# A change to a kernel

A Trainium2 kernel in raw Bass. Each change is traced through the code before it is run; then its result is given, and at the end why.

## The inputs

The reference program's inputs, by name, type and shape:

~~~text
x: float32 [64, 64, 1024]
cond_512: float32 [64, 128]
L0_cond_weights: float32 [4, 64, 64, 3]
L0_cond_biases: float32 [4, 64]
L0_cond_mod_w: float32 [4, 64, 128]
L0_cond_mod_b: float32 [4, 64]
L1_cond_weights: float32 [4, 64, 64, 3]
L1_cond_biases: float32 [4, 64]
L1_cond_mod_w: float32 [4, 64, 128]
L1_cond_mod_b: float32 [4, 64]
L2_cond_weights: float32 [4, 64, 64, 3]
L2_cond_biases: float32 [4, 64]
L2_cond_mod_w: float32 [4, 64, 128]
L2_cond_mod_b: float32 [4, 64]
L3_cond_weights: float32 [4, 64, 64, 3]
L3_cond_biases: float32 [4, 64]
L3_cond_mod_w: float32 [4, 64, 128]
L3_cond_mod_b: float32 [4, 64]
~~~

## The kernel

This version passes the check below. Parts that the changes do not touch are left out, as marked.

~~~python
from contextlib import ExitStack
import numpy as np
import concourse.bass as bass
from concourse import mybir
F32 = mybir.dt.float32
F32R = mybir.dt.float32r
ALU = mybir.AluOpType
ACT = mybir.ActivationFunctionType
IDENT = ACT.Identity
NB, C, L, SD = 64, 64, 1024, 128
NBLK, NLAY, K = 4, 4, 3
NL = NBLK * NLAY
SCALE = 1.0 / float(np.sqrt(C * K ** 2))
EPS = 1e-8
M = L // 2
XW = M + 1
ZPAD = 2
GS = 8
NG = NB // GS
NR = 3
QS = 4
STEPS = [(p % NG, p // NG) for p in range(NG * NBLK)]
NS = len(STEPS)
NN = NS * GS
# ... lines 25 to 30 stand in the diff
TAP_SUMS, FIRST_TAP_SUMS = 21, 4
FIRST = 32
# ... lines 33 to 43 left out
NY, NO, NS_ = 8, 3, 8
# ... lines 45 to 48 left out
LT = {2: 0, 0: 1, 3: 2}
NT = 7
BLUR_E, BLUR_O, BLUR_M, BLUR_SUM = 6.0, 15.0, 20.0, 32.0
KS = 10
PAIR = 2 * (NT + 1) * C
EVEN, ODD, CORR, NONE = slice(1, 8, 2), slice(2, 8, 2), 0, 9
ZP, OP, VG, EP = 0, 2, 4, 6
# ... lines 56 to 76 left out
def build(nc, x, ends, pack, taps, w3in, small, sets, out):
    ctx = ExitStack()
    with ctx:
        def sb(name, shape, dt=F32):
            return ctx.enter_context(nc.sbuf_tensor(name, shape, dt))
        def sem(name):
            return ctx.enter_context(nc.semaphore(name))
        ps = ctx.enter_context(nc.psum_tensor("ps", [128, 8, 512], F32))
# ... lines 85 to 94 left out
        w1h = sb("w1h", [128, NW, 4, C], F32R)
        w1l = sb("w1l", [128, NW, 4, C], F32R)
        w1d = sb("w1d", [128, NW, 4, C], F32R)
# ... lines 98 to 104 left out
        zh = [sb(f"zh{i}", [128, M + 4], F32R) for i in range(2)]
        zl = [sb(f"zl{i}", [128, M + 4], F32R) for i in range(2)]
        w3q = sb("w3q", [128, 2, QS, C])
        w3h = sb("w3h", [128, 2, QS, C], F32R)
        w3l = sb("w3l", [128, QS, C], F32R)
        vf = sb("vf", [128, 3, QS, C])
        vh = sb("vh", [128, 3, QS, C], F32R)
        vl = sb("vl", [128, 2, QS, C], F32R)
        v4 = sb("v4", [128, QS, C])
        kp = sb("kp", [128, KS, 2, C])
        gf = sb("gf", [128, NT, 2, C])
        gh = sb("gh", [128, 3, 2, NT + 1, C], F32R)
        gl = sb("gl", [128, 3, 2, NT + 1, C], F32R)
# ... lines 118 to 124 left out
        warm = sb("warm", [128, GS])
        eps = sb("eps", [128, 1])
        wts = sb("wts", [C, 3, C])
        LC = NLAY * C
# ... lines 129 to 131 left out
        wsq = xcols(0, LC * K)[0:C].rearrange("p (l t c) -> p l t c", l=NLAY, t=K)
        wsum = wsq[:, :, 0, :]
        ssq = xcols(LC * K, LC)[0:C].rearrange("p (l b) -> p l b", l=NLAY)
        sall, dall, var, tmp = (xcols(LC * K + (1 + i) * LC, LC).rearrange("p (l b) -> p l b", l=NLAY) for i in range(4))
# ... lines 136 to 142 left out
        w1T = pk[:, :, OFF_W1T:OFF_W2].rearrange("p k (t c) -> p k t c", t=K)
        w2f = pk[:, :, OFF_W2:OFF_WT].rearrange("p k (j c) -> p k j c", j=4)
        wT2 = pk[:, :, OFF_WT:OFF_W1N].rearrange("p k (l t c) -> p k l t c", l=3, t=K)
        wT = wT2[0:C]
# ... lines 147 to 149 left out
        ot = pk[:, :, OT:OT + NO * C].rearrange("p k (j c) -> p k j c", j=NO)
        st_ = pk[:, :, ST:ST + NSET].rearrange("p k (j c) -> p k j c", j=NS_)
# ... lines 152 to 165 stand in the diff
        s_pack = [sem(f"s_pack{k}") for k in range(NBLK)]
        s_taps = [sem(f"s_taps{k}") for k in range(NBLK)]
# ... lines 168 to 179 left out
        def v_at(n):
            if n in V_LATE or n in V_LATE.values():
                return (V_LATE[n] + V_LEAD) // QS if n in V_LATE else None
            q, i = divmod(n + V_LEAD, QS)
            return q if i == 0 and 0 <= q < NQ else None
        def g_at(n):
            if n in G_LATE or n in G_LATE.values():
                return (G_LATE[n] + G_LEAD) // QS if n in G_LATE else None
            q, i = divmod(n + G_LEAD, QS)
            return q if i == 0 and 0 <= q < NQ else None
        def flat(a):
            return a.rearrange("p i t c -> p (i t c)")
        def own(a, h):
# ... lines 193 to 199 stand in the diff
                if i in EDGE_STEPS:
                    return k, EDGE_STEPS.index(i)
# ... lines 202 to 241 left out
        def _(sp):
# ... lines 243 to 254 left out
            def store(n):
                p, use = pair_of(n)
                st, k, b, sl = where(n)
                if k < NBLK - 1:
                    sp.wait_ge(s["xnew"], n + 1)
                else:
                    sp.wait_ge(s["oed"], b + 1)
                if n == NN - 1:
                    sp.wait_ge(s["xlast"], 1)
                    sp.dma_start(out[b, :, 0:M // 2], X[:, sl, 0:M // 2]).then_inc(s["olast"], 16)
                    sp.wait_ge(s["xlast"], 2)
                    sp.dma_start(out[b, :, M // 2:XW], X[:, sl, M // 2:XW]).then_inc(s_out[p], 16)
# ... lines 267 to 273 stand in the diff
                        if h % 2 == 0:
                            sp.dma_start(a[C:128, C:], a[0:C, 0:PAIR - C]).then_inc(s[name], 16)
# ... lines 276 to 280 left out
            sp.dma_start(pk[:, 0, OFF_W1T:OFF_W2], pack[0, :, OFF_W1T:OFF_W2]).then_inc(s["w1t"], 16)
            sp.dma_start(pk[0:C, 0, OFF_WT + K * C:OFF_W1N], taps[0, 0:C, K * C:OFF_W1N - OFF_WT]).then_inc(s["wa"], 16)
# ... lines 283 to 319 left out
        def _(pe):
            fl = ps[:, EP:EP + 2, :].rearrange("p k n -> p (k n)")
            def twice(at, n, a, b, first=True, last=True):
                for h in range(2):
                    m = pe.matmul(fl[h * C:(h + 1) * C, at:at + n], a, b, start=first, stop=last, skip_group_check=True)
                return m
            def setup(k, stage):
                if stage == STYLE:
# ... lines 328 to 332 left out
                    m.then_inc(s["Sp"], 1)
                elif stage == DEMOD:
                    pe.wait_ge(s["sq"], k + 1)
                    pe.wait_ge(s["ws"], k)
# ... lines 337 to 339 left out
                    m.then_inc(s["Dp"], 1)
                elif stage == BIAS_U:
                    pe.wait_ge(s["bv1"], k + 1)
                    pe.wait_ge(s["wts"], k + 1)
# ... lines 344 to 347 left out
                elif stage == BIAS_S:
# ... lines 349 to 351 left out
                    m = twice(4 * NB, NB, wts[:, LT[3], :], bv[:, 1, :])
                    m.then_inc(s["bp2"], 1)
            def first_style(l, bank):
                for h in range(2):
# ... lines 356 to 364 stand in the diff
            pe.wait_ge(s["c_small"], 16)
            first_style(2, ZP).then_inc(s["Sp2"], 1)
            idle_products(1)
            pe.wait_ge(s["wsq2"], 1)
            pe.wait_ge(s["sq2"], 1)
            for t in range(K):
                m = twice(512 + 2 * NB, NB, wsq[:, LT[2], t, :], ssq[:, 2, :], t == 0, t == K - 1)
            m.then_inc(s["Dp2"], 1)
            pe.wait_ge(s_pack[0], 16)
# ... lines 374 to 385 stand in the diff
                conv0_high(n)
                conv0_low(n)
            def conv0_high(n):
                k, o = where(n)[1], ps[:, ZP + n % 2, :]
                ah, al, h = w0h[:, k % NW], w0l[:, k % NW], xh[n % 3]
                pe.wait_ge(s["xhi"], n + 1)
                if n >= 2:
                    pe.wait_ge(s["zlo"], n - 1)
# ... lines 394 to 399 left out
            def conv0_low(n):
                k, o = where(n)[1], ps[:, ZP + n % 2, :]
                ah, l = w0h[:, k % NW], xl[n % 3]
                pe.wait_ge(s["xlo"], n + 1)
                for d in range(2):
                    m = add(o, ah[:, 2 * d:2 * d + 2, :], l[:, d:d + M], last=(d == 1))
                m.then_inc(s["conv0"], 1)
            def convg(n):
# ... lines 408 to 410 left out
                if n == NN - 1:
                    pe.wait_ge(s["zlo"], n + 1)
                    pe.wait_ge(s["xnew"], n - 1)
                    for part, name in ((0, "cglast"), (M // 2, "convg")):
                        for j, d in enumerate((1, 0, -1, -2)):
                            c, to = slice(ZPAD + d + part, ZPAD + d + part + M // 2), ps[:, EP if part else OP + b, part:part + M // 2]
                            add(to, h[:, 2 * j:2 * j + 2, :], zh[b][:, c], first=(j == 0))
                            add(to, h[:, 2 * j:2 * j + 2, :], zl[b][:, c])
                            m = add(to, l[:, 2 * j:2 * j + 2, :], zh[b][:, c], last=(j == 3))
                        m.then_inc(s[name], 1)
                    return
                pe.wait_ge(s["zlo"], n + 1)
# ... lines 423 to 429 stand in the diff
                    add(o, h[:, j:j + 2, :], zh[b][:, c], first=(j == 0))
                    add(o, h[:, j:j + 2, :], zl[b][:, c])
# ... lines 432 to 438 stand in the diff
            def v_products(q):
                k = STEPS[q * QS // GS][1]
                wh, wl, wd, wdl = w2h[:, k % NW], w2l[:, k % NW], w2d[:, k % NW], w2dl[:, k % NW]
                a = ps[:, VG, :].rearrange("p (o s c) -> p o s c", o=2, s=QS)
                b = ps[:, VG + 1, 0:QS * C].rearrange("p (s c) -> p s c", s=QS)
                left, right = slice(0, 2), slice(2, 4)
                pe.wait_ge(s["w2hi"], k + 1)
                if q >= 1:
                    pe.wait_ge(s["kev"], q)
                    pe.wait_ge(s["w3h"], q + 1)
                else:
                    pe.wait_ge(s["w3ha"], 1)
                if q == 1:
                    pe.wait_ge(s["kevd"], 1)
# ... lines 453 to 457 left out
                if q:
                    pe.wait_ge(s["w3l"], q + 1)
                else:
                    pe.wait_ge(s["w3la"], 1)
                add(a[:, 0], wh[:, left, :], w3l[:, :, :])
                add(a[:, 1], wh[:, right, :], w3l[:, :, :])
                if q == 0:
                    pe.wait_ge(s["w3l"], 1)
# ... lines 466 to 469 left out
            def k_products(q):
# ... lines 471 to 490 left out
            def edge(k, stage):
# ... lines 492 to 515 left out
                elif stage == 2:
                    pe.wait_ge(s["ye"], k + 1)
                    pe.wait_ge(s_sets[k], 16)
                    if k < NBLK - 1:
                        pe.wait_ge(s["sq"], k + 2)
# ... lines 521 to 525 left out
                else:
# ... lines 527 to 530 left out
                    mm(at(EP + 1, RIGHT, 1, top), ot[:, k, 0, :], se[:, S_R2, :], True, False)
                    mm(at(EP + 1, LEFT, 1, low), ot[:, k, 1, :], se[:, S_L, :], False, True)
# ... lines 533 to 559 stand in the diff
                if n == FIRST_BIAS_U:
                    setup(0, BIAS_U)
                k, stage = edge_at(n)
                if k is not None and stage < 3:
# ... lines 564 to 578 stand in the diff
            act.dma_start(pk[0:C, 0, OFF_WT:OFF_WT + K * C], taps[0, 0:C, 0:K * C]).then_inc(s["wa2"], 16)
            act.dma_start(pk[:, 0, OFF_W2:OFF_WT], pack[0, :, OFF_W2:OFF_WT]).then_inc(s["w2f"], 16)
            fl = ps[:, EP:EP + 2, :].rearrange("p k n -> p (k n)")
            def squares(k):
                act.activation(wsq[:, 0:3], wT[:, k], ACT.Square)
                act.activation(wsq[:, 3], w1T[0:C, k], ACT.Square).then_inc(s["wsq"], 1)
            def w2hi(k):
                if k >= NW:
                    act.wait_ge(s["V"], (k - NW + 1) * NB // QS)
                act.activation(w2h[:, k % NW], w2f[:, k], ACT.Copy)
                act.activation(w2d[0:C, k % NW, 0:K], w2f[0:C, k, 0:K], ACT.Copy)
                act.activation(w2d[C:128, k % NW], w2f[0:C, k], ACT.Copy).then_inc(s["w2hi"], 1)
            def w0hi(k):
                if k >= NW:
                    act.wait_ge(s["conv0"], (k - NW + 1) * NB)
                act.activation(w0h[:, k % NW], w0f[:, k], ACT.Copy).then_inc(s["w0hi"], 1)
            def w1hi(k):
                if k >= NW:
                    act.wait_ge(s["K"], (k - NW + 1) * NB // QS)
                act.activation(w1h[0:C, k % NW, 0:K], w1T[0:C, k], ACT.Copy)
                act.activation(w1h[C:128, k % NW, 1:K + 1], w1T[C:128, k], ACT.Copy)
                act.activation(w1d[:, k % NW, 0:K], w1T[:, k], ACT.Copy).then_inc(s["w1hi"], 1)
            def root(l, count, at=slice(0, NB)):
                act.wait_ge(s["rcp"], count)
                act.activation(dall[:, l, at], tmp[:, l, at], ACT.Sqrt).then_inc(s["sqrt"], 1)
            def setup(k, stage):
                if stage == SQUARES:
                    act.wait_ge(s_pack[k], 16)
                    act.wait_ge(s_taps[k], 16)
                    act.wait_ge(s["Dp"], k)
# ... lines 609 to 615 left out
            def xhi(n):
                st, k, b, sl = where(n)
                act.wait_ge(s["S0"], k + 1)
                if k == 0:
                    p, use = pair_of(n)
                    act.wait_ge(s_in[p], 16 * use)
                else:
                    act.wait_ge(s["eap"], applied(st))
                if n >= 3:
                    act.wait_ge(s["conv0"], n - 2)
                act.activation(xh[n % 3][:, 0:XW], X[:, sl, :], ACT.Copy, scale=tab["S0"][:, k, b:b + 1]) \
                    .then_inc(s["xhi"], 1)
            def zhi(n):
# ... lines 629 to 645 left out
            def w3hi(q):
                act.wait_ge(s["w3q"], q + 1)
                if q >= 1:
                    act.wait_ge(s["V"], q)
                act.activation(w3h[:, :, :, :], w3q[:, :, :, :], ACT.Copy).then_inc(s["w3h"], 1)
            def vfull(q):
                act.wait_ge(s["V"], q + 1)
                if q >= 1:
                    act.wait_ge(s["vl"], q)
                pv = ps[:, VG:VG + 2, :].rearrange("p k (o s c) -> p (k o) s c", s=QS, c=C)[:, 0:3]
                for j in range(QS):
                    st, k, b, sl_ = where(q * QS + j)
                    ins = act.activation(vf[:, :, j, :], pv[:, :, j, :], ACT.Copy, scale=tab["E1"][:, k, b:b + 1])
                ins.then_inc(s["vf"], 1)
            def vhi(q):
                act.wait_ge(s["vf"], q + 1)
                if q >= 1:
                    act.wait_ge(s["K"], q)
                act.activation(vh[:, 0:2, :, :], vf[:, 0:2, :, :], ACT.Copy).then_inc(s["vh"], 1)
                act.activation(vh[0:C, 2, :, :], vf[0:C, 2, :, :], ACT.Copy).then_inc(s["vh2"], 1)
            def evict(q, j, part):
                st, k, b, sl_ = where(q * QS + j)
                rows, i = slice(j // 2 * C, (j // 2 + 1) * C), j % 2
                got = ps[:, VG:VG + 2, :].rearrange("p k (r s c) -> p (k r) s c", r=2, c=C)
                of, to = ((slice(0, C), EVEN), (slice(C, 128), slice(CORR, 8, 2)))[part]
                return act.activation(kp[rows, to, i, :], got[of, :, j, :], ACT.Copy, scale=tab["T1s"][of, k, b:b + 1])
            def kev(q, part):
                if part == 0:
                    act.wait_ge(s["K"], q + 1)
                    act.wait_ge(s["t1s"], STEPS[q * QS // GS][1] + 1)
                    if QS * q >= FIRST:
                        act.wait_ge(s["rest"], 1)
                    act.wait_ge(s["fir"], q)
                for j in range(QS):
                    ins = evict(q, j, part)
                if part == 1:
                    ins.then_inc(s["kev"], 1)
            def ghi(q):
                act.wait_ge(s["fir"], q + 1)
                act.activation(gf[:, 0:NT:NT - 1], kp[:, 1:8:6], ACT.Copy).then_inc(s["gfe"], 1)
                act.wait_ge(s["gfe"], q)
                for h in (2 * q, 2 * q + 1):
                    act.wait_ge(s["convg"], 2 * max(h - 2, 0))
# ... lines 689 to 695 stand in the diff
                act.wait_ge(s["fir"], 1)
                rows, dst = own(gh, 1)
                act.activation(dst, gf[rows], ACT.Copy).then_inc(s["gsh"], 1)
            def glo_copy(i):
                act.wait_ge(s["glf"], i + 1)
                act.activation(gl[C:128, 0, i, 1:NT + 1, :], gl[0:C, 0, i, 0:NT, :].bitcast(F32), ACT.Copy) \
                    .then_inc(s[("gl0", "gl1")[i]], 1)
            first = slice(0, FIRST)
            act.wait_ge(s["warm"], 1)
            act.activation(warm[:, :], warm[:, :], ACT.Sqrt)
            act.wait_ge(s["c_small"], 16)
            act.wait_ge(s["Sp2"], 1)
            act.activation(ssq[:, 2, :], ps[0:C, ZP, 2 * NB:3 * NB], ACT.Square, bias=vec[0:C, 2:3]).then_inc(s["sq2"], 1)
# ... lines 709 to 731 stand in the diff
            act.activation(tab["S0"][:, 0, :], sall[:, 0, :], ACT.Copy).then_inc(s["S0"], 1)
            xhi(0)
            act.wait_ge(s["vfa"], 1)
            act.activation(vh[:, 0:2, :, :], vf[:, 0:2, :, :], ACT.Copy).then_inc(s["vh"], 1)
            act.wait_ge(s["vf"], 1)
            act.activation(vh[0:C, 2, :, :], vf[0:C, 2, :, :], ACT.Copy).then_inc(s["vh2"], 1)
            root(slice(0, NLAY), 2, first)
            w3hi(1)
# ... lines 740 to 769 stand in the diff
                if n + 3 < NN:
# ... lines 771 to 784 stand in the diff
                    vhi(v_at(n - 1))
                k, stages = setup_at(n - 1)
# ... lines 787 to 792 left out
                if n == FIRST_VAR:
                    act.wait_ge(s["Dp"], 1)
                    act.activation(var[:, :, FIRST:], fl[:, 512:512 + LC].rearrange("p (l b) -> p l b", b=NB)[:, :, FIRST:], IDENT,
                                   bias=eps[:, 0:1], scale=SCALE * SCALE).then_inc(s["var0"], 1)
# ... lines 797 to 801 left out
        def _(dve):
            chain, scaled = [0], [0]
            def link(ins):
                chain[0] += 1
                ins.then_inc(s["dve_set"], 1)
                dve.wait_ge(s["dve_set"], chain[0])
# ... lines 808 to 810 left out
            def recip(l, count, at=slice(0, NB)):
                if count > NPART:
                    dve.wait_ge(s["var"], count - NPART)
# ... lines 814 to 822 left out
            def setup(k, stage):
# ... lines 824 to 830 left out
                    dve.tensor_tensor(wsum, wsum, wsq[:, :, 2, :], ALU.add).then_inc(s["ws"], 1)
# ... lines 832 to 834 left out
                    dve.tensor_tensor(ssq, sall[0:C], sall[0:C], ALU.mult).then_inc(s["sq"], 1)
# ... lines 836 to 858 left out
                elif stage == SPLIT_W:
# ... lines 860 to 864 left out
                    for h in range(2):
                        ins = dve.tensor_tensor(w2dl[h * C:(h + 1) * C, k % NW], w2f[0:C, k, 0:2], w2h[0:C, k % NW, 0:2].bitcast(F32),
                                                ALU.subtract)
                    ins.then_inc(s["wl"], 1)
                elif stage == SPLIT_1:
                    dve.wait_ge(s["w1hi"], k + 1)
                    hi, own = w1h[:, k % NW].bitcast(F32), w1d[:, k % NW].bitcast(F32)
# ... lines 872 to 874 left out
                    dve.tensor_tensor(w1d[0:C, k % NW, 3], w1T[0:C, k, 2], own[0:C, 2], ALU.subtract).then_inc(s["w1l"], 1)
# ... lines 876 to 892 left out
            def xlo(n):
                st, k, b, sl = where(n)
                dve.wait_ge(s["xhi"], n + 1)
                dve.scalar_tensor_tensor(xl[n % 3][:, 0:XW], X[:, sl, :], tab["S0"][:, k, b:b + 1],
                                         xh[n % 3][:, 0:XW].bitcast(F32), ALU.mult, ALU.subtract).then_inc(s["xlo"], 1)
            def zlo(n):
                st, k, b, sl = where(n)
                dve.wait_ge(s["zhi"], n + 1)
                dve.scalar_tensor_tensor(zl[n % 2][:, ZPAD:ZPAD + M], ps[:, ZP + n % 2, :], tab["bx"][:, k, b:b + 1],
                                         zh[n % 2][:, ZPAD:ZPAD + M].bitcast(F32), ALU.add, ALU.subtract) \
                    .then_inc(s["zlo"], 1)
            def xnew(n):
                st, k, b, sl = where(n)
                dve.wait_ge(s["convg"], n + 1)
                if k == NBLK - 1:
                    dve.wait_ge(s["xb"], b + 1)
                dve.scalar_tensor_tensor(X[:, sl, 0:M], ps[:, OP + n % 2, :], tab["D3"][:, k, b:b + 1], X[:, sl, 0:M],
                                         ALU.mult, ALU.add).then_inc(s["xnew"], 1)
# ... lines 911 to 919 left out
            def vlo(q):
                dve.wait_ge(s["vh2"], q + 1)
                dve.tensor_tensor(v4[C:128], vf[0:C, 2], vh[0:C, 2].bitcast(F32), ALU.subtract).then_inc(s["v4"], 1)
                dve.wait_ge(s["vh"], q + 1)
                dve.tensor_tensor(vl[:, :, :, :], vf[:, 0:2], vh[:, 0:2].bitcast(F32), ALU.subtract).then_inc(s["vlp"], 1)
                dve.wait_ge(s["v4"], q + 1)
                dve.tensor_tensor(vh[C:128, 2], v4[C:128], vf[C:128, 2], ALU.add).then_inc(s["vl"], 1)
            def step(ins):
                chain[0] += 1
                ins.then_inc(s["dve_set"], 1)
            def settle():
                dve.wait_ge(s["dve_set"], chain[0])
# ... lines 932 to 934 left out
            def fir_even(rows, i):
                step(dve.tensor_tensor(kp[rows, 1, i, :], kp[rows, 1, i, :], kp[rows, CORR, i, :], ALU.add))
                settle()
                step(dve.scalar_tensor_tensor(gf[rows, 1:5, i, :], kp[rows, 1:8:2, i, :], BLUR_O, kp[rows, 3:10:2, i, :],
                                              ALU.mult, ALU.add))
                step(dve.scalar_tensor_tensor(gf[rows, 5, i, :], kp[rows, 7, i, :], BLUR_O, kp[rows, 5, i, :], ALU.mult, ALU.add))
                settle()
                step(more(rows, i, slice(2, 5), slice(1, 6, 2), BLUR_O))
                settle()
                step(dve.tensor_tensor(gf[rows, 3:5, i, :], gf[rows, 3:5, i, :], kp[rows, 1:4:2, i, :], ALU.add))
            def fir_odd(rows, i):
                settle()
                step(more(rows, i, slice(1, 4), ODD, BLUR_E))
                settle()
# ... lines 949 to 960 stand in the diff
                    dve.wait_ge(s["convg"], 2 * max(h - 2, 0))
                    rows, dst = own(gl, h)
                    dve.tensor_tensor(dst, gf[rows], own(gh, h)[1].bitcast(F32), ALU.subtract).then_inc(s["gsl"], 1)
            def glo_first(i):
                dve.wait_ge(s[("gh0", "gh1")[i]], 1)
                dve.tensor_tensor(gl[0:C, 0, i, 0:NT, :], gf[0:C, :, i, :], gh[0:C, 0, i, 0:NT, :].bitcast(F32), ALU.subtract) \
                    .then_inc(s["glf"], 1)
            def glo_rest():
                dve.wait_ge(s["gsh"], 1)
                rows, dst = own(gl, 1)
                dve.tensor_tensor(dst, gf[rows], own(gh, 1)[1].bitcast(F32), ALU.subtract).then_inc(s["gsl"], 1)
# ... lines 972 to 998 left out
                dve.tensor_tensor(w3q[:, part, :, :], w, e, ALU.mult).then_inc(s[("w3qa", "w3q")[part]], 1)
            def w3first_low(part):
                hi = w3h[:, :, :, :].bitcast(F32)
                if part == 0:
                    dve.wait_ge(s["w3ha"], 1)
                    dve.tensor_tensor(w3l[:, :, :], w3q[:, 0], hi[:, 0], ALU.subtract).then_inc(s["w3la"], 1)
                    return
                dve.wait_ge(s["w3h"], 1)
                dve.tensor_tensor(w3h[C:128, 1], w3q[C:128, 1], hi[C:128, 1], ALU.subtract).then_inc(s["w3l"], 1)
            def vfirst():
                dve.wait_ge(s["V"], 1)
                pv = ps[:, VG:VG + 2, :].rearrange("p k (o s c) -> p (k o) s c", s=QS, c=C)
                for o, name in ((slice(0, 2), "vfa"), (slice(2, 3), "vf")):
                    e = tab["E1"][:, 0, 0:QS].unsqueeze(1).unsqueeze(3).broadcast_to([128, o.stop - o.start, QS, C])
                    dve.tensor_tensor(vf[:, o, :, :], pv[:, o], e, ALU.mult).then_inc(s[name], 1)
            def vfirst_low():
                dve.wait_ge(s["vh"], 1)
                dve.tensor_tensor(vl[:, :, :, :], vf[:, 0:2], vh[:, 0:2].bitcast(F32), ALU.subtract).then_inc(s["vlp"], 1)
                dve.wait_ge(s["vh2"], 1)
                dve.tensor_tensor(v4[C:128], vf[0:C, 2], vh[0:C, 2].bitcast(F32), ALU.subtract).then_inc(s["v4"], 1)
                dve.wait_ge(s["v4"], 1)
                dve.tensor_tensor(vh[C:128, 2], v4[C:128], vf[C:128, 2], ALU.add).then_inc(s["vl"], 1)
# ... lines 1021 to 1029 left out
            def first_rest():
# ... lines 1031 to 1035 left out
                first_scales(at).then_inc(s["rest"], 1)
                dve.wait_ge(s["rest"], 1)
            def evict_first(j):
                i, rows = j % 2, slice(j // 2 * C, (j // 2 + 1) * C)
                got = ps[C:128, VG:VG + 2, :].rearrange("p k (r s c) -> p (k r) s c", r=2, c=C)
                return dve.tensor_scalar(kp[rows, CORR:8:2, i, :], got[:, :, j, :], tab["T1s"][C:128, 0, j:j + 1], None, ALU.mult)
# ... lines 1042 to 1054 left out
            dve.wait_ge(s["Sp3"], 1)
# ... lines 1056 to 1059 left out
            link(dve.tensor_tensor(T0["E2"][:, first], sall[:, 3, first], dall[:, 2, first], ALU.mult))
            dve.wait_ge(s["w3in"], 16)
            w3first(0)
            dve.wait_ge(s["w2hi"], 1)
            dve.wait_ge(s["w2f"], 16)
# ... lines 1065 to 1079 stand in the diff
            first_pair(first).then_inc(s["t1s"], 1)
            first_scales(first).then_inc(s["bx0"], 1)
# ... lines 1082 to 1111 stand in the diff
                if due is None and n + 3 < NN:
                    xlo(n + 3)
                xnew(n - 1)
                if due is not None:
                    dve.wait_ge(s["kev"], due + 1)
                    dve.wait_ge(s["gsh"], 2 * due - 1)
                    fir_even(whole, both)
                if n + 1 < NN:
                    zlo(n + 1)
                if due is not None:
                    fir_odd(whole, both).then_inc(s["fir"], 1)
                    if n + 3 < NN:
# ... lines 1124 to 1131 stand in the diff
                        setup(*job)
                k, stages = setup_at(n)
                for stage in stages:
                    setup(k, stage)
                if n == FIRST_RECIP:
                    dve.wait_ge(s["var0"], 1)
# ... lines 1138 to 1146 left out
        def _(pool):
            counts, open_ = {"w3q": 1, "w3l": 1}, {}
            def sig(ins, name="chp", by=1):
                ins.then_inc(s[name], by)
                counts[name] = open_[name] = counts.get(name, 0) + by
            def fence():
                for name, n in open_.items():
                    pool.wait_ge(s[name], n)
                open_.clear()
            def link(ins):
                sig(ins)
                fence()
            def pads(a, cols):
                link(pool.memset(a[:, cols].bitcast(F32), 0.0))
            def w3s(q):
                st, k, b, sl = where(q * QS)
                if k >= 1:
                    pool.wait_ge(s["e2"], k)
                    pool.wait_ge(s["w3rest"], 16)
                pool.wait_ge(s["w3l"], q)
                if QS * q >= FIRST and k == 0:
                    pool.wait_ge(s["rest"], 1)
                e = tab["E2"][:, k, b:b + QS].unsqueeze(1).unsqueeze(3).broadcast_to([128, 2, QS, C])
                w = w3f[:, k, :, :].unsqueeze(2).broadcast_to([128, 2, QS, C])
                sig(pool.tensor_tensor(w3q[:, :, :, :], w, e, ALU.mult), "w3q")
            def w3lo(q):
                pool.wait_ge(s["w3h"], q + 1)
                fence()
                hi = w3h[:, :, :, :].bitcast(F32)
                link(pool.tensor_tensor(w3h[C:128, 1], w3q[C:128, 1], hi[C:128, 1], ALU.subtract))
                sig(pool.tensor_tensor(w3l[:, :, :], w3q[:, 0], hi[:, 0], ALU.subtract), "w3l")
            sig(pool.memset(warm[:, :], 0.0), "warm")
            for a in (w1h, w1l):
                link(pool.memset(a[0:C, :, K, :].bitcast(F32), 0.0))
# ... lines 1181 to 1197 stand in the diff
            link(pool.tensor_tensor(w2dl[0:C, 0], w2f[0:C, 0, 0:2], w2hi[:, 0:2], ALU.subtract))
# ... lines 1199 to 1223 stand in the diff
                if i == 0:
                    if k == 0:
                        pool.wait_ge(s["wb"], 32)
                        pool.wait_ge(s["coef"], 16)
                        pool.wait_ge(s["wa"], 16)
                    pool.wait_ge(s["w1l"], k + 1)
# ... lines 1230 to 1232 left out
                of = (slice(0, NY), slice(NY, NY + NO))[i]
# ... lines 1234 to 1241 left out
            def tap_sums(k):
                if k == 0:
                    pool.wait_ge(s["wa2"], 16)
                    pool.wait_ge(s["wa"], 16)
# ... lines 1246 to 1249 left out
                sig(pool.tensor_tensor(wts[:, :, :], wts[:, :, :], wT[:, k, :, 2, :], ALU.add), "wts")
# ... lines 1251 to 1325 left out
            def finish(n):
                st, k, b, sl = where(n)
                if n < NN - 1:
                    pool.wait_ge(s["xnew"], n + 1)
# ... lines 1330 to 1332 left out
                fence()
                at, to = X[C:128, sl, 0:M:M - 1], X[0:C, sl, 1:M + 1:M - 1]
                sig(pool.tensor_tensor(at, at, ev[C:128], ALU.add))
                sig(pool.tensor_tensor(to, to, ev[0:C], ALU.add), "oed")
# ... lines 1337 to 1346 stand in the diff
                if i == GATHER and st >= 1 and STEPS[st - 1][1] < NBLK - 1:
                    gather(st - 1)
                if ends_at(n) is not None:
# ... lines 1350 to 1415 left out
        for rows, slots in ((slice(0, C), (1, 0, None, 2, 1, 0, None, 2)), (slice(C, 128), (2, 1, 0, None, 0, None, 2, 1))):
# ... lines 1417 to 1428 left out
~~~

## The check

Each version is built for the chip and then run in the instruction-level simulator with its race detector on. The run must end, and the outputs must be finite and agree with the reference within bounds. A version can fail by a data race, a semaphore race, a deadlock, NaN or inf, wrong values, a read of memory that it has not written, or a refusal by the build. The simulator fills memory that was never written with NaN and refuses most reads of bytes that still belong to an earlier tile.

## Change 1, to the kernel above

~~~diff
--- before.py
+++ after.py
@@ -25,6 +25,7 @@
 NQ = NN // QS
 V_LEAD, G_LEAD = 7, 4
 V_LATE, G_LATE = {2: 1}, {1: 0}
+FIRST_GHI = 3
 NW = 2
 FIRST_EDGES, EDGE_SLOT, EDGE_STEPS = 16, 4, (0, 3, 5, 7)
 GATHER, APPLY = 1, 2
@@ -152,14 +153,14 @@
         s = {n: sem(f"s_{n}") for n in [
             "c_small", "w3in",
             "w2hi", "w0hi", "wl", "w2l", "w0l", "w1hi", "w1l", "S0", "t1s", "wsq", "w1t", "w2f", "wa2", "wa", "coef", "w0f", "wb", "w3rest",
-            "w1z", "w3qa", "w3ha", "w3la", "vfa", "kevd", "rest", "Sp3", "ws", "wts", "Sp", "sq", "Dp", "var", "rcp", "var0", "sqrt", "e2", "warm",
+            "w1z", "w1ha", "w3qa", "w3ha", "w3la", "vfa", "kevd", "rest", "Sp3", "ws", "wts", "Sp", "sq", "Dp", "var", "rcp", "var0", "sqrt", "e2", "warm",
             "Sp2", "sall3", "sall", "wsq2", "sq2", "Dp2", "ws0", "glf",
             "bv1", "bp1", "bv2", "bp2", "tabs",
             "z0", "bx0", "idle",
             "xhi", "xlo", "conv0", "zhi", "zlo", "convg", "cglast", "xnew", "xlast", "olast",
             "xb", "oed", "ety", "eto",
-            "w3q", "w3h", "w3l", "V", "vf", "vh", "vh2", "vlp", "v4", "vl", "K", "kev0", "kev", "fir0", "fir",
-            "kz", "gfe", "gh0", "gh1", "gl0", "gl1", "gsh", "gsl", "ghd", "gld",
+            "w3q", "w3h", "w3l", "V", "vf", "vh", "vh2", "vlp", "v4", "vl", "K", "kev", "fir",
+            "kz", "gfe", "gh0", "gh1", "gl0", "gl1", "gsh", "gsl", "ghd0", "gld0", "ghd", "gld",
             "xend", "xr", "xg", "zE", "zv", "ze", "yE", "yv", "ye", "sE", "sv", "se", "oE", "ov", "en",
             "eap",
             "dve_set", "chp"]}
@@ -193,7 +194,7 @@
             rows, slots = ((slice(0, C), slice(0, NT)), (slice(C, 128), slice(1, NT + 1)))[h % 2]
             return rows, a[rows, h % 3, :, slots, :].rearrange("p i t c -> p t i c")
         def landed(q):
-            return 16 * (1 + 2 * q)
+            return 32 * q if q else 16
         def edge_at(n):
             for k in range(NBLK):
                 i = n - k * NB - (EDGE_SLOT if k else FIRST_EDGES)
@@ -267,7 +268,7 @@
                 else:
                     sp.dma_start(out[b], X[:, sl, :]).then_inc(s_out[p], 16)
             def spread(q):
-                for name, ready, of in (("ghd", "gsh", gh), ("gld", "gsl", gl)):
+                for name, ready, of in (("ghd" if q else "ghd0", "gsh", gh), ("gld" if q else "gld0", "gsl", gl)):
                     for h in ((2 * q, 2 * q + 1) if q else (1,)):
                         sp.wait_ge(s[ready], h)
                         a = flat(of[:, h % 3]).bitcast(F32)
@@ -356,9 +357,9 @@
                     m = pe.matmul(ps[h * C:(h + 1) * C, bank, l * NB:(l + 1) * NB], mw2first if l == 2 else mwT[:, 0, l, :], styleT,
                                   start=True, stop=True, skip_group_check=True)
                 return m
-            def idle_products(count, of=1):
+            def idle_products(count):
                 for _ in range(count):
-                    pe.matmul(ps[:, OP + 1, 0:256], zl[of][:, ZPAD:ZPAD + 128], zl[of][:, ZPAD:ZPAD + 256], start=True, stop=True,
+                    pe.matmul(ps[:, OP + 1, 0:256], zl[1][:, ZPAD:ZPAD + 128], zl[1][:, ZPAD:ZPAD + 256], start=True, stop=True,
                               skip_group_check=True)
             pe.wait_ge(s["idle"], 1)
             idle_products(6)
@@ -374,12 +375,7 @@
             first_style(3, ZP + 1).then_inc(s["Sp3"], 1)
             first_style(1, EP)
             first_style(0, EP).then_inc(s["Sp"], 1)
-            idle_products(2)
-            pe.wait_ge(s["ws0"], 1)
-            pe.wait_ge(s["sq"], 1)
-            for l in (0, 1, 3):
-                m = twice(512 + l * NB, NB, wsum[:, 3 if l == 1 else LT[l], :], ssq[:, l, :])
-            m.then_inc(s["Dp"], 1)
+            idle_products(6)
             def add(out_ap, a, b, first=False, last=False):
                 return pe.matmul(out_ap, a, b, start=first, stop=last, skip_group_check=True)
             def conv0(n):
@@ -423,7 +419,7 @@
                 if n < 2:
                     pe.wait_ge(s[("gh0", "gh1")[n]], 2)
                 elif i == 0 or n == 2:
-                    pe.wait_ge(s["ghd"], landed(q))
+                    pe.wait_ge(s["ghd" if q else "ghd0"], landed(q))
                 if n >= 2:
                     pe.wait_ge(s["xnew"], n - 1)
                 for j, c in taps_at:
@@ -432,7 +428,7 @@
                 if n < 2:
                     pe.wait_ge(s[("gl0", "gl1")[n]], 1)
                 elif i == 0 or n == 2:
-                    pe.wait_ge(s["gld"], landed(q))
+                    pe.wait_ge(s["gld" if q else "gld0"], landed(q))
                 for j, c in taps_at:
                     m = add(o, l[:, j:j + 2, :], zh[b][:, c], last=(j == 6))
                 m.then_inc(s["convg"], 1)
@@ -533,27 +529,30 @@
                     mm(at(EP + 1, RIGHT, 1, top), ot[:, k, 1, :], se[:, S_R1, :], False, True)
                     mm(at(EP + 1, RIGHT, 1, low), ot[:, k, 2, :], se[:, S_R, :], True, True).then_inc(s["oE"], 1)
             v_products(0)
-            idle_products(4)
+            pe.wait_ge(s["ws0"], 1)
+            pe.wait_ge(s["sq"], 1)
+            for l in (0, 1, 3):
+                m = twice(512 + l * NB, NB, wsum[:, 3 if l == 1 else LT[l], :], ssq[:, l, :])
+            m.then_inc(s["Dp"], 1)
+            idle_products(2)
             k_products(0)
             conv0(0)
             conv0_high(1)
-            idle_products(5)
+            idle_products(4)
             v_products(1)
-            idle_products(4)
+            idle_products(14)
             pe.wait_ge(s["z0"], 1)
             for n in range(NN):
                 if g_at(n) is not None and n not in G_LATE:
                     k_products(g_at(n))
                 if n == 0:
+                    conv0_low(1)
                     convg(0)
-                    conv0_low(1)
-                elif n == 1:
-                    conv0_high(2)
-                    idle_products(4, 0)
-                    convg(1)
-                    conv0_low(2)
+                    k_products(1)
                 elif n + 1 < NN:
                     conv0(n + 1)
+                if n in V_LATE:
+                    v_products(v_at(n))
                 k, stages = setup_at(n)
                 for stage in stages:
                     setup(k, stage)
@@ -564,15 +563,13 @@
                     edge(k, stage)
                     for job in behind(k, stage):
                         setup(*job)
-                if n > 1:
+                if n > 0:
                     convg(n)
                 if k is not None and stage == 3:
                     edge(k, stage)
                     for job in behind(k, stage):
                         setup(*job)
-                if n in G_LATE:
-                    k_products(g_at(n))
-                if v_at(n) is not None:
+                if v_at(n) is not None and n not in V_LATE:
                     v_products(v_at(n))
         @block.scalar
         def _(act):
@@ -689,7 +686,7 @@
                     rows, dst = own(gh, h)
                     act.activation(dst, gf[rows], ACT.Copy).then_inc(s["gsh"], 1)
             def ghi_first(i):
-                act.wait_ge(s[("fir0", "fir")[i]], 1)
+                act.wait_ge(s["fir"], 1)
                 for rows, to in ((slice(0, C), slice(0, NT)), (slice(C, 128), slice(1, NT + 1))):
                     act.activation(gh[rows, 0, i, to, :], gf[0:C, :, i, :], ACT.Copy).then_inc(s[("gh0", "gh1")[i]], 1)
             def ghi_rest():
@@ -709,23 +706,23 @@
             act.wait_ge(s["w2f"], 16)
             act.activation(w2h[:, 0], w2f[:, 0], ACT.Copy).then_inc(s["w2hi"], 1)
             act.wait_ge(s["w1t"], 16)
-            act.activation(wsq[:, 3], w1T[0:C, 0], ACT.Square)
-            act.wait_ge(s["wa"], 16)
-            act.activation(wsq[:, 1:3], wT[:, 0, 1:3], ACT.Square).then_inc(s["wsq"], 1)
+            act.wait_ge(s["w1z"], 1)
+            act.activation(w1h[0:C, 0, 0:K], w1T[0:C, 0], ACT.Copy)
+            act.activation(w1h[C:128, 0, 1:K + 1], w1T[C:128, 0], ACT.Copy).then_inc(s["w1ha"], 1)
             root(2, 1, first)
             act.wait_ge(s["sall3"], 1)
             act.activation(ssq[:, 3, :], ps[0:C, ZP + 1, 3 * NB:4 * NB], ACT.Square, bias=vec[0:C, 3:4])
             act.wait_ge(s["Sp"], 1)
             act.activation(ssq[:, 1, :], ps[0:C, EP, NB:2 * NB], ACT.Square, bias=vec[0:C, 1:2])
             act.activation(ssq[:, 0, :], ps[0:C, EP, 0:NB], ACT.Square, bias=vec[0:C, 0:1]).then_inc(s["sq"], 1)
-            act.wait_ge(s["w1z"], 1)
-            act.activation(w1h[0:C, 0, 0:K], w1T[0:C, 0], ACT.Copy)
+            act.activation(w1d[:, 0, 0:K], w1T[:, 0], ACT.Copy).then_inc(s["w1hi"], 1)
             act.wait_ge(s["w3qa"], 1)
             act.activation(w3h[:, 0], w3q[:, 0], ACT.Copy).then_inc(s["w3ha"], 1)
+            act.activation(wsq[:, 3], w1T[0:C, 0], ACT.Square)
             act.wait_ge(s["w3q"], 1)
             act.activation(w3h[:, 1], w3q[:, 1], ACT.Copy).then_inc(s["w3h"], 1)
-            act.activation(w1h[C:128, 0, 1:K + 1], w1T[C:128, 0], ACT.Copy)
-            act.activation(w1d[:, 0, 0:K], w1T[:, 0], ACT.Copy).then_inc(s["w1hi"], 1)
+            act.wait_ge(s["wa"], 16)
+            act.activation(wsq[:, 1:3], wT[:, 0, 1:3], ACT.Square).then_inc(s["wsq"], 1)
             act.wait_ge(s["w0f"], 16)
             w0hi(0)
             act.wait_ge(s["sall"], 1)
@@ -740,30 +737,26 @@
             xhi(1)
             act.wait_ge(s["K"], 1)
             act.wait_ge(s["t1s"], 1)
-            evict(0, 0, 0)
-            evict(0, 2, 0).then_inc(s["kev0"], 1)
-            evict(0, 1, 0)
-            evict(0, 3, 0)
-            act.wait_ge(s["kevd"], 1)
-            evict(0, 1, 1)
-            evict(0, 3, 1).then_inc(s["kev"], 1)
+            for j in range(QS):
+                ins = evict(0, j, 0)
+            ins.then_inc(s["kev"], 1)
             zhi(0)
+            vfull(1)
+            vhi(1)
+            xhi(2)
+            w3hi(2)
             act.wait_ge(s["z0"], 1)
             ghi_first(0)
-            xhi(2)
-            vfull(1)
+            zhi(1)
             glo_copy(0)
-            vhi(1)
-            zhi(1)
             ghi_first(1)
             ghi_rest()
+            xhi(3)
             glo_copy(1)
-            xhi(3)
+            kev(1, 0)
             zhi(2)
+            kev(1, 1)
             xhi(4)
-            kev(1, 0)
-            kev(1, 1)
-            w3hi(2)
             for n in range(2, NN):
                 if v_at(n + 1) is not None and n + 1 not in V_LATE:
                     w3hi(v_at(n + 1))
@@ -771,14 +764,16 @@
                     xhi(n + 3)
                 if g_at(n) is not None:
                     kev(g_at(n), 0)
-                if n - 1 in V_LATE:
-                    vfull(v_at(n - 1))
-                    vhi(v_at(n - 1))
+                if n == FIRST_GHI:
+                    ghi(g_at(n - 2))
                 if n + 1 < NN:
                     zhi(n + 1)
+                if n in V_LATE:
+                    vfull(v_at(n))
+                    vhi(v_at(n))
                 if g_at(n) is not None:
                     kev(g_at(n), 1)
-                if g_at(n - 2) is not None:
+                if g_at(n - 2) is not None and n != FIRST_GHI:
                     ghi(g_at(n - 2))
                 if v_at(n - 1) is not None and n - 1 not in V_LATE:
                     vfull(v_at(n - 1))
@@ -949,12 +944,11 @@
                 step(more(rows, i, slice(2, 5), ODD, BLUR_M))
                 settle()
                 return more(rows, i, slice(3, 6), ODD, BLUR_E)
-            def fir_first(i, name):
-                rows = slice(0, 128)
-                fir_even(rows, i)
-                step(dve.tensor_copy(gf[rows, 0:NT:NT - 1, i, :], kp[rows, 1:8:6, i, :]))
-                fir_odd(rows, i).then_inc(s[name], 1)
             whole, both = slice(0, 128), slice(0, 2)
+            def fir_first():
+                fir_even(whole, both)
+                step(dve.tensor_copy(gf[:, 0:NT:NT - 1, :, :], kp[:, 1:8:6, :, :]))
+                fir_odd(whole, both).then_inc(s["fir"], 1)
             def glo(q):
                 for h in (2 * q, 2 * q + 1):
                     dve.wait_ge(s["gsh"], h)
@@ -1065,15 +1059,16 @@
             dve.tensor_tensor(w2l[:, 0], w2f[:, 0], w2h[:, 0].bitcast(F32), ALU.subtract).then_inc(s["w2l"], 1)
             w3first(1)
             w3first_low(0)
+            w3first_low(1)
             dve.wait_ge(s["sq2"], 1)
             dve.tensor_tensor(sall[:, 2], ps[:, ZP, 2 * NB:3 * NB], vec[:, 2:3].broadcast_to([128, NB]), ALU.add)
             dve.wait_ge(s["sq"], 1)
             link(dve.tensor_tensor(sall[:, 0:2], fl[:, 0:2 * NB].rearrange("p (l b) -> p l b", l=2), bc(vec[:, 0:2], NB), ALU.add))
             dve.tensor_tensor(T0["E1"], sall[:, 2, :], sall[:, 1, :], ALU.mult).then_inc(s["sall"], 1)
-            w3first_low(1)
+            dve.wait_ge(s["sall"], 1)
+            vfirst()
             dve.wait_ge(s["Dp"], 1)
             first_var(slice(0, NLAY))
-            vfirst()
             recip(slice(0, NLAY), 2, first)
             vfirst_low()
             newton(slice(0, NLAY), 2, first)
@@ -1082,30 +1077,40 @@
             xlo(0)
             dve.wait_ge(s["t1s"], 1)
             dve.wait_ge(s["K"], 1)
-            step(evict_first(0))
-            evict_first(2).then_inc(s["kevd"], 1)
-            dve.wait_ge(s["kev0"], 1)
+            for j in range(QS):
+                ins = evict_first(j)
+            ins.then_inc(s["kevd"], 1)
+            dve.wait_ge(s["kev"], 1)
             dve.wait_ge(s["kz"], 1)
             dve.wait_ge(s["kevd"], 1)
-            settle()
-            fir_first(slice(0, 1), "fir0")
+            fir_first()
+            xlo(1)
             zlo(0)
             glo_first(0)
-            xlo(1)
-            dve.wait_ge(s["kev"], 1)
-            fir_first(slice(1, 2), "fir")
+            vlo(1)
             zlo(1)
             glo_first(1)
-            vlo(1)
             xlo(2)
             glo_rest()
             step(dve.tensor_copy(T0["D3"][:, first], dall[:, 3, first]))
-            xlo(3)
             settle()
             xnew(0)
+            xlo(3)
             zlo(2)
+            xnew(1)
+            dve.wait_ge(s["kev"], 2)
+            dve.wait_ge(s["gsh"], 1)
+            fir_even(whole, both)
+            zlo(3)
+            fir_odd(whole, both).then_inc(s["fir"], 1)
             xlo(4)
-            for n in range(2, NN):
+            vlo(2)
+            glo(1)
+            xlo(5)
+            xnew(2)
+            zlo(4)
+            xlo(6)
+            for n in range(4, NN):
                 due = g_at(n - 1)
                 if v_at(n - 2) is not None and n - 2 not in V_LATE:
                     vlo(v_at(n - 2))
@@ -1124,8 +1129,6 @@
                         xlo(n + 3)
                 if g_at(n - 2) is not None:
                     glo(g_at(n - 2))
-                if n - 1 in V_LATE:
-                    vlo(v_at(n - 1))
                 if edge_at(n)[0] is not None:
                     edge(*edge_at(n))
                     for job in behind(*edge_at(n)):
@@ -1181,17 +1184,24 @@
                 link(pool.memset(a[C:128, :, 0, :].bitcast(F32), 0.0))
             sig(pool.memset(w1d[C:128, :, K, :].bitcast(F32), 0.0), "w1z")
             fence()
+            for a in (zh[0], zh[1], zl[0], zl[1]):
+                for cols in (slice(0, ZPAD), slice(ZPAD + M, ZPAD + M + 2)):
+                    pads(a, cols)
+            fence()
             pool.wait_ge(s["wa2"], 16)
             sig(pool.tensor_tensor(wsq[:, LT[2]], wT[:, 0, LT[2]], wT[:, 0, LT[2]], ALU.mult), "wsq2")
             fence()
+            link(pool.memset(gh[0:C, :, :, NT, :].bitcast(F32), 0.0))
+            link(pool.memset(gh[C:128, :, :, 0, :].bitcast(F32), 0.0))
             pool.wait_ge(s["w2f"], 16)
             sig(pool.tensor_copy(w2d[0:C, 0, 0:K], w2f[0:C, 0, 0:K]))
             sig(pool.tensor_copy(w2d[C:128, 0], w2f[0:C, 0]))
+            pool.wait_ge(s["w1ha"], 1)
+            pool.wait_ge(s["w1t"], 16)
             fence()
-            pool.wait_ge(s["wsq"], 1)
-            link(pool.tensor_tensor(wsum[:, 1:NLAY], wsq[:, 1:NLAY, 0, :], wsq[:, 1:NLAY, 1, :], ALU.add))
-            sig(pool.tensor_tensor(wsum[:, 1:NLAY], wsum[:, 1:NLAY], wsq[:, 1:NLAY, 2, :], ALU.add), "ws0")
-            fence()
+            hi, own = w1h[:, 0].bitcast(F32), w1d[:, 0].bitcast(F32)
+            link(pool.tensor_tensor(w1l[0:C, 0, 0:K], w1T[0:C, 0], hi[0:C, 0:K], ALU.subtract))
+            link(pool.tensor_tensor(w1l[C:128, 0, 1:K + 1], w1T[C:128, 0], hi[C:128, 1:K + 1], ALU.subtract))
             pool.wait_ge(s["w2hi"], 1)
             w2hi = w2h[0:C, 0].bitcast(F32)
             link(pool.tensor_tensor(w2d[0:C, 0, 3], w2f[0:C, 0, 2], w2hi[:, 2], ALU.subtract))
@@ -1199,25 +1209,20 @@
             sig(pool.tensor_tensor(w2dl[C:128, 0], w2f[0:C, 0, 0:2], w2hi[:, 0:2], ALU.subtract), "wl")
             fence()
             pool.wait_ge(s["w1hi"], 1)
-            pool.wait_ge(s["w1t"], 16)
-            hi, own = w1h[:, 0].bitcast(F32), w1d[:, 0].bitcast(F32)
-            link(pool.tensor_tensor(w1l[0:C, 0, 0:K], w1T[0:C, 0], hi[0:C, 0:K], ALU.subtract))
-            link(pool.tensor_tensor(w1l[C:128, 0, 1:K + 1], w1T[C:128, 0], hi[C:128, 1:K + 1], ALU.subtract))
-            w3s(1)
-            fence()
             link(pool.tensor_tensor(w1dl[:, 0], w1T[:, 0, 0:2], own[:, 0:2], ALU.subtract))
             sig(pool.tensor_tensor(w1d[0:C, 0, 3], w1T[0:C, 0, 2], own[0:C, 2], ALU.subtract), "w1l")
             fence()
+            pool.wait_ge(s["wsq"], 1)
+            link(pool.tensor_tensor(wsum[:, 1:NLAY], wsq[:, 1:NLAY, 0, :], wsq[:, 1:NLAY, 1, :], ALU.add))
+            sig(pool.tensor_tensor(wsum[:, 1:NLAY], wsum[:, 1:NLAY], wsq[:, 1:NLAY, 2, :], ALU.add), "ws0")
+            fence()
+            w3s(1)
             pool.wait_ge(s["w0hi"], 1)
             sig(pool.tensor_tensor(w0l[:, 0], w0f[:, 0], w0h[:, 0].bitcast(F32), ALU.subtract), "w0l")
             fence()
             sig(pool.memset(kp[:, NONE], 0.0), "kz")
-            for a in (zh[0], zh[1], zl[0], zl[1]):
-                for cols in (slice(0, ZPAD), slice(ZPAD + M, ZPAD + M + 2)):
-                    pads(a, cols)
-            for a in (gh, gl):
-                link(pool.memset(a[0:C, :, :, NT, :].bitcast(F32), 0.0))
-                link(pool.memset(a[C:128, :, :, 0, :].bitcast(F32), 0.0))
+            link(pool.memset(gl[0:C, :, :, NT, :].bitcast(F32), 0.0))
+            link(pool.memset(gl[C:128, :, :, 0, :].bitcast(F32), 0.0))
             sig(pool.memset(ye[0:C, Q_R1, :], 0.0), "z0")
             fence()
             def build(k, i):
@@ -1337,10 +1342,11 @@
                 fence()
             pool.wait_ge(s["K"], 1)
             w3lo(1)
-            pool.wait_ge(s["xlo"], 4)
+            w3s(2)
+            pool.wait_ge(s["zlo"], 2)
             for n in range(NN):
                 st, i = divmod(n, GS)
-                if v_at(n + 2) is not None:
+                if v_at(n + 2) is not None and n + 2 not in V_LATE:
                     w3s(v_at(n + 2))
                 for m in finished_at(n):
                     finish(m)
~~~

### Trace

1. The hunks in order.
- Constants: `FIRST_GHI = 3`.
- Semaphores: `w1ha`, `ghd0`, `gld0` added; `kev0`, `fir0` removed.
- `landed(q)` becomes 32q, or 16 for q=0. `spread` and `convg` pick `ghd0`/`gld0` for q=0.
- PE: `idle_products` loses `of`. The Dp product (bank EP+1) moves behind `v_products(0)`. Trips 0 to 2 are reordered.
- ACT: w1h is copied earlier; `ghi_first` waits on `fir`; part 0 of all four evictions stays here; `ghi(1)` moves to n=3 and `vfull(2)` to n=2.
- DVE: one `fir_first` over both i; four `evict_first`; `vfirst` before Dp; trips 2 and 3 unrolled.
- Pool: pads, w1l, wsum and `w3s(2)` are reordered; the pre-loop wait becomes `zlo` 2.

2. Indices. NN=256, NQ=64. `v_at(2)`=2, `v_at(1)`=None, `v_at(5)`=3. `g_at(1)`=1, `g_at(0)`=None, `g_at(4)`=2. PE issues k_products(1) at n=0, and `n not in G_LATE` skips it at n=1. v_products(2) comes at n=2 before convg(2), and the later line excludes V_LATE. Each product is issued once.

3. Does the prologue cycle? DVE `w3first_low(1)` now waits `w3h` 1 before it does `sall`. ACT reaches that increment through root(2,1), `sall3`, `Sp`, `w3qa` and `w3q`. DVE produces `w3qa` and `w3q` before its wait, and E2, which uses dall[2] and sall[3], lies earlier still. Nothing on ACT before `w3h` needs `sall`, so there is no cycle there.

4. PE v_products(0) needs `w2hi`, `w3ha`, `w3la` and `w3l` 1, none of which waits for Dp. PE then waits for `ws0` from Pool. Pool needs `w1ha`, `w2hi`, `w1hi` and `wsq`, all issued by ACT before it waits for `sall`. The Dp product writes EP+1, and the preceding `sq` covers ssq. DVE `vfirst` waits V 1 and sall 1, then Dp. That closes.

5. Who writes w1h before Pool subtracts it? ACT copies both halves after `w1z`, which follows Pool's linked memsets, and increments `w1ha` on the second copy. Pool waits `w1ha` and `w1t`. w1d is copied later under `w1hi`, and `own` is read only after Pool's `wait_ge(s["w1hi"], 1)`. The wsum adds follow `wsq`, whose increment comes after the square into `wsq[:, 3]` on the same queue.

6. PSUM during eviction: ACT part 0 reads `of = slice(0, C)`, partitions 0-63 of VG and VG+1. DVE `evict_first` reads `ps[C:128, VG:VG+2]`, partitions 64-127. The Trainium skill's PSUM page says different quadrants of a bank may be accessed together, so no collision arises. The kp targets are slots 1,3,5,7 against 0,2,4,6. v_products(1) waits both `kev` 1 and `kevd` 1 before it overwrites the banks.

7. Were waits lost with the removed `settle()`? The four evictions increment `kevd` on the last one, and DVE waits for it; DVE is a strict FIFO. `kz` and `kev` 1 are waited as well. `fir_first` writes the gf end slots through `step`, and fir_odd settles before its final increment. ACT ghi_first reads gf after `fir` 1.

8. First trips, cycle check. ACT: zhi(0), then vfull(1) needs V 2. PE v_products(1) needs kev 1, kevd, w3h 2 and w3l 2. Pool gives w3l 2 through w3lo(1) once K 1 holds, with z0 issued before. ACT w3hi(2) needs w3q 3: Pool `w3s(2)` follows w3lo(1) directly, behind `w3l` 2. It overwrites w3q only after w3hi(1) and w3lo(1) have read it.

9. PE conv0_low(1) needs xlo 2, and DVE does xlo(1) right after fir_first. zhi(1) then gets conv0 2. DVE order is zlo(0), glo_first(0), vlo(1), zlo(1), glo_first(1), xlo(2). Their needs gh0, vh 2, zhi 2 and gh1 come from ACT in the matching order. convg(0) gets gl0 from glo_copy(0); k_products(1) gets vl 2 from vlo(1).

10. ACT kev(1,0) waits K 2 and fir 1. zhi(2) wants conv0 3, from PE n=1, with xlo 3. DVE xnew(0), xlo(3), zlo(2), xnew(1) need convg 1 and 2, both before v_products(2). DVE `kev` 2 comes from kev(1,1). zlo(3) needs ACT zhi(3), which conv0(3) feeds with xlo 4 and zlo 2. No loop closes.

11. Does vlo(2) before xnew(2) block? It needs vfull(2) at ACT n=2, which needs V 3. PE has issued it ahead of convg(2), with kev 2 ready. Its w3l 3 is Pool's w3lo(2); that call is in the omitted part of the Pool loop, and no printed line puts it behind xnew(2). glo(1) then needs ghi(1).

12. ghi(1) at ACT n=3 waits fir 2 and convg 2; both are available without xnew(2). It reads kp slots 1 and 7 before kev(2) at n=4 overwrites them. h=2 fills slot 2 of gh and h=3 fills slot 0, the latter guarded by convg 2. The `n != FIRST_GHI` test prevents a second call.

13. Could the earlier h=2 DMA satisfy convg(2)'s wait? It increments `ghd`, while convg(2) waits `ghd0` 16, which only the h=1 DMA meets. convg(4) waits `ghd` 32, two DMAs of 16. A DMA for h=4 cannot help meet that: ghi(2) runs at ACT n=6 after zhi(7), which needs conv0(7), issued by PE after convg(4) and convg(5). At q=63 the wait is 2016, from 126 DMAs.

14. gf overwrite: fir_even for q=1 waits `gsh` 1, given after ghi_first and ghi_rest on ACT, and DVE's own glo calls precede it with a `settle()` in between. gl pads finish before `z0`; ACT waits z0 before gh0 and gh1, and glo waits on those.

15. Unrolled trips against the loop: xlo 0..6, xnew 0..2, zlo 0..4 in the prologue. n=4 then does xlo(7), xnew(3), zlo(5). glo(1) and vlo(2) each occur once. Edges start at 16. The trip-2 and trip-3 `setup_at` and FIRST_* values are in omitted lines and are not judged.

16. idle_products reads zl[1] columns 2..257; pads touch 0-1 and 514-515. zlo(1) writes zl[1] only after conv0_low(1), which is behind the idle products on PE. `tensor_copy` on gf takes matching [2,2,64] views.

17. Weighing: no printed line gives a race, cycle or unwritten read. The riskiest new access is the early gh DMA for h=2, closed by the split `"ghd" if q else "ghd0"` with `landed`. What remains is hidden placement, of w3lo(2) and of the load gates. The forecast is a pass.

Verdict before the run: it passes the check (chance of passing: 79 in 100).

### Result

The version passed the check. It also gave the right result on a Trainium2 chip.

## Why change 1 passed

A near version failed with a data race:

~~~text
RaceCondition: Single-core race (core 0)
READ(t_E1) without proper synchronization with prior op WRITE(t_E1) which is DVE instruction #18, but this READ is only synchronized with DVE instructions through #17.
Prior Instruction I-14578 : DVE TensorTensor wait:S[s_dve_set]>=7 out=[dt.float32@t_E1_set:[[256, 128], [1, 64]]] in=[dt.float32@scr_set+1152:[[2816, 128], [1, 64]], dt.float32@scr_set+1088:[[2816, 128], [1, 64]]] op=AluOpType.mult  update:S[s_sall]++1
[cut]
~~~

From that version to this one:

~~~diff
--- before.py
+++ after.py
@@ -161,5 +161,5 @@
             "xb", "oed", "ety", "eto",
             "w3q", "w3h", "w3l", "V", "vf", "vh", "vh2", "vlp", "v4", "vl", "K", "kev", "fir",
-            "kz", "gfe", "gh0", "gh1", "gl0", "gl1", "gsh", "gsl", "ghd", "gld",
+            "kz", "gfe", "gh0", "gh1", "gl0", "gl1", "gsh", "gsl", "ghd0", "gld0", "ghd", "gld",
             "xend", "xr", "xg", "zE", "zv", "ze", "yE", "yv", "ye", "sE", "sv", "se", "oE", "ov", "en",
             "eap",
@@ -195,5 +195,5 @@
             return rows, a[rows, h % 3, :, slots, :].rearrange("p i t c -> p t i c")
         def landed(q):
-            return 16 * (1 + 2 * q)
+            return 32 * q if q else 16
         def edge_at(n):
             for k in range(NBLK):
@@ -269,5 +269,5 @@
                     sp.dma_start(out[b], X[:, sl, :]).then_inc(s_out[p], 16)
             def spread(q):
-                for name, ready, of in (("ghd", "gsh", gh), ("gld", "gsl", gl)):
+                for name, ready, of in (("ghd" if q else "ghd0", "gsh", gh), ("gld" if q else "gld0", "gsl", gl)):
                     for h in ((2 * q, 2 * q + 1) if q else (1,)):
                         sp.wait_ge(s[ready], h)
@@ -420,5 +420,5 @@
                     pe.wait_ge(s[("gh0", "gh1")[n]], 2)
                 elif i == 0 or n == 2:
-                    pe.wait_ge(s["ghd"], landed(q))
+                    pe.wait_ge(s["ghd" if q else "ghd0"], landed(q))
                 if n >= 2:
                     pe.wait_ge(s["xnew"], n - 1)
@@ -429,5 +429,5 @@
                     pe.wait_ge(s[("gl0", "gl1")[n]], 1)
                 elif i == 0 or n == 2:
-                    pe.wait_ge(s["gld"], landed(q))
+                    pe.wait_ge(s["gld" if q else "gld0"], landed(q))
                 for j, c in taps_at:
                     m = add(o, l[:, j:j + 2, :], zh[b][:, c], last=(j == 6))
@@ -1066,4 +1066,5 @@
             link(dve.tensor_tensor(sall[:, 0:2], fl[:, 0:2 * NB].rearrange("p (l b) -> p l b", l=2), bc(vec[:, 0:2], NB), ALU.add))
             dve.tensor_tensor(T0["E1"], sall[:, 2, :], sall[:, 1, :], ALU.mult).then_inc(s["sall"], 1)
+            dve.wait_ge(s["sall"], 1)
             vfirst()
             dve.wait_ge(s["Dp"], 1)
~~~

The weak place is the move of `vfirst()` to directly behind the multiply that writes `T0["E1"]`. `vfirst` reads `tab["E1"][:, 0, 0:QS]`. Its own `dve.wait_ge(s["V"], 1)` orders it behind `v_products(0)`, whose last wait for DVE work is `w3l` 1 from `w3first_low(1)`, now ahead of the multiply, so it says nothing about that multiply. The link before the multiply covers the DVE instructions only up to the add into `sall[:, 0:2]`, not the multiply.

The near version lacked the wait. Its message names the multiply by output `t_E1_set` and update `s_sall`, calls it DVE instruction #18, and finds the later read synchronized only through #17. That multiply itself waits for `s_dve_set` 7, the link. The cut message does not print the reader; the adjacent `vfirst()` is the likely one. The passing version adds `dve.wait_ge(s["sall"], 1)`, which the multiply's completion meets.

The rule comes from the message and from the Trainium skill: VectorE's drain does not make a same-engine read-after-write safe, and a semaphore does. Before the change, `w3first_low(1)`, the `Dp` wait and `first_var` stood between writer and reader. What `first_var` waits for is left out, but `w3first_low(1)` already protected the read: `v_products(0)` waits for its `w3l` 1, and `vfirst` waits for the `V` 1 of `v_products(0)`.

The versions also differ in `ghd0`/`gld0`. The message says nothing of that pair, and no run with only the `sall` wait added is shown.

The trace in hindsight. The forecast was right, but the decisive place got one clause: step 4, "`vfirst` waits V 1 and sall 1, then Dp". It lists the wait without asking who writes E1 or why a wait on the same engine is needed. Step 1 is false where it says that `ghi(1)` moves to n=3: the old loop already called it there through `g_at(n - 2)`, and the change only puts it ahead of `zhi(4)` in that trip. Step 9 is loose where it says "in the matching order": ACT issues `vhi(1)` before `ghi_first(0)`, while DVE needs `gh0` before `vh` 2, which is harmless. Step 17's weighing, "The riskiest new access is the early gh DMA for h=2", is not borne out by the run shown: the near version's reported race was the E1 read, which the step does not mention. Step 13's counts hold: 32 needs two DMAs, and 126 DMAs give 2016. Steps 9 to 11 lean partly on left-out lines, the `vl` wait of `k_products` and the call of `w3lo(2)`; step 15 sets its hidden values aside. The pass settles the doubt over `w3lo(2)` and the load gates in the simulator, and the chip run gave the right result.

To carry over. When a VectorE read is moved directly behind the VectorE instruction that writes its operand, check for a wait that covers that writer, such as one on its own semaphore; a link on the instruction before it does not cover it, nor does a wait on another engine's product unless that engine had waited for the writer or for later VectorE work.
